# A change to a kernel

A Trainium2 kernel in raw Bass. Each change is traced through the code before it is run; then its result is given, and at the end why.

## The inputs

From the reference program:

~~~python
kernel_name = 'mk_xattn_ffn_d4_seqx_r4_f731e7'
~~~

The reference program's inputs, by name, type and shape:

~~~text
x: float32 [2, 1024, 256]
ctx_1024: float32 [2, 64, 256]
itok_BxS_8_8191: int32 [2, 1024]
itok_BxS2_1_8191: int32 [2, 64]
mask_BxSxS2_if1: int32 [2, 1024, 64]
L0_xattn_w_cq: float32 [256]
L0_xattn_b_cq: float32 []
L0_xattn_w_c: float32 [256]
L0_xattn_b_c: float32 []
L0_xattn_w_q: float32 [256]
L0_xattn_b_q: float32 []
L0_xattn_W_l: float32 [256, 1024]
L0_xattn_b_l: float32 [256]
L0_ffn_wqkv: float32 [2, 256, 1536]
L0_ffn_q_scale: float32 [2, 64]
L0_ffn_k_scale: float32 [2, 64]
L0_ffn_wo: float32 [2, 512, 256]
L0_ffn_ln_g: float32 [2, 256]
L0_ffn_ln_b: float32 [2, 256]
L0_ffn_w1: float32 [2, 256, 1364]
L0_ffn_b1: float32 [2, 1364]
L0_ffn_w2: float32 [2, 682, 256]
L0_ffn_b2: float32 [2, 256]
L1_ffn_w_router: float32 [8, 256]
L1_ffn_w_gate: float32 [512, 256]
L1_ffn_w_down: float32 [8, 256, 512]
L2_xattn_w_q: float32 [256, 256]
L2_xattn_b_q: float32 [256]
L2_xattn_w_k: float32 [256, 256]
L2_xattn_b_k: float32 [256]
L2_xattn_w_v: float32 [256, 256]
L2_xattn_b_v: float32 [256]
L2_xattn_w_o: float32 [256, 256]
L2_xattn_b_o: float32 [256]
L2_ffn_clip_x: float32 [1]
L2_ffn_clip_down: float32 [1]
L2_ffn_w_gate: float32 [704, 256]
L2_ffn_w_up: float32 [704, 256]
L2_ffn_w_down: float32 [256, 704]
L3_xattn_W_q: float32 [256, 256]
L3_xattn_W_k: float32 [256, 256]
L3_xattn_W_v: float32 [256, 256]
L3_xattn_W_o: float32 [256, 256]
L3_ffn_gate_w: float32 [256, 8]
L3_ffn_w1: float32 [8, 256, 512]
L3_ffn_w2: float32 [8, 512, 256]
~~~

## The kernel

This version passes the check below. Parts that the changes do not touch are left out, as marked.

~~~python
from contextlib import ExitStack
import numpy as np
import concourse.bass as bass
from concourse import mybir
ALU = mybir.AluOpType
ACT = mybir.ActivationFunctionType
AX = mybir.AxisListType
F32 = mybir.dt.float32
BF16 = mybir.dt.bfloat16
I32 = mybir.dt.int32
U32 = mybir.dt.uint32
P = 128
BATCH, SEQ, D = 2, 1024, 256
CTX = 64
DCH = D // P
TILES = SEQ // P
ALL_TILES = BATCH * TILES
EPS = 1e-5
MASKED = -1e30
# ... lines 20 to 22 left out
        self.sem, self.base, self.per = sem, LIFT, 0
# ... lines 24 to 26 left out
    def at(self, turn, k=1):
        return turn * self.per + (self.base + k)
    def before(self, turn, k=1):
# ... lines 30 to 32 left out
class Chain:
    def __init__(self, sem):
        self.sem = sem
    def begin(self, engine):
        self.engine, self.n = engine, 0
        engine.sem_clear(self.sem)
    def link(self, instruction):
        self.n += 1
        instruction.then_inc(self.sem, 1)
        self.engine.wait_ge(self.sem, self.n)
def memory(e, ctx, stage):
    return lambda name, shape, dt=F32: ctx.enter_context(e.nc.sbuf_tensor(f"{stage}_{name}", shape, dt))
def flat(ap):
    return ap.rearrange("p a b -> p (a b)")
def tile_of(buf, it, b):
    return flat(buf[:, bass.ds(it + b * TILES, 1), :])
# ... lines 49 to 57 left out
        self.scores_psum = new("scores_psum")
        self.max_ready = new("max_ready")
        self.probs_ready = new("probs_ready")
        self.probsT_psum = new("probsT_psum")
# ... lines 62 to 74 left out
        self.hT_ready = new("hT_ready")
        self.sq_ready = new("sq_ready")
        self.v_ready = new("v_ready")
# ... lines 78 to 91 left out
        self.h2_ready = new("h2_ready")
        self.h2T_psum = new("h2T_psum")
        self.h2T_ready = new("h2T_ready")
# ... lines 95 to 97 left out
        self.bias_ready = new("bias_ready")
        self.pT_act = new("pT_act")
        self.pT_dve = new("pT_dve")
        self.hid_psum = new("hid_psum")
        self.gate_ready = new("gate_ready")
        self.ff_ready = new("ff_ready")
# ... lines 104 to 126 left out
        self.v_psum = new("v_psum")
# ... lines 128 to 131 left out
        self.scaled = new("scaled")
# ... lines 133 to 136 left out
def build(nc, dram, out):
    with ExitStack() as ctx:
        def sem(name):
            return ctx.enter_context(nc.semaphore(name))
        e = Env(nc, dram, out)
        sb = lambda name, shape, dt=F32: ctx.enter_context(nc.sbuf_tensor(name, shape, dt))
        e.psum = ctx.enter_context(nc.psum_tensor("banks", [P, 8, 512], F32))
        e.ps = [e.psum[:, i, :] for i in range(8)]
# ... lines 145 to 147 left out
        e.ident = sb("ident", [P, P])
        e.ident_bf = sb("ident_bf", [P, P], BF16)
# ... lines 150 to 208 left out
GROUP = ALL_TILES // GROUPS
def group_stats_dve(e, v, g):
    s, dve, own = e.s, e.chain["dve"], slice(g * GROUP, (g + 1) * GROUP)
# ... lines 212 to 219 left out
def group_stats_pool(e, p, g):
    s, own = e.s, slice(g * GROUP, (g + 1) * GROUP)
# ... lines 222 to 232 left out
    for ch in range(DCH):
        mm = pe.transpose(e.ps[bank][:, ch * P:(ch + 1) * P], e.cs[:, b, ch * P:(ch + 1) * P], e.ident[:])
# ... lines 235 to 255 left out
def pipeline(engine, order, turns, width, item, first, step, cuts=None, wait=None, depth=3):
# ... lines 257 to 275 left out
def turns_of_tiles(engine, order, first, step, depth=3):
    pipeline(engine, order, TILES, 1, lambda it, n: it, first, step, depth=depth)
def tiles(engine, order, first, step, depth=3):
    pipeline(engine, order, TILES, BATCH, Tile, first, step, depth=depth)
# ... lines 280 to 288 left out
        sb = memory(e, ctx, "l0_ffn_in")
# ... lines 290 to 296 left out
        self.mask32 = sb("mask32", [P, 3, 2 * P])
# ... lines 298 to 301 left out
        sb = memory(e, ctx, "l0_xattn_in")
# ... lines 303 to 344 left out
def l0_xattn(e, given, ffn):
    nc, s, d, ps = e.nc, e.s, e.dram, e.ps
    with ExitStack() as ctx:
        sb = memory(e, ctx, "l0_xattn")
# ... lines 349 to 361 left out
        top = sb("top", [P, BATCH])
# ... lines 363 to 394 left out
        both = (s.c_kept, s.cT_kept, s.c_ready, s.cT_psum, s.cT_ready, s.scores_psum, s.max_ready, s.probsT_psum, s.probsT_ready,
                s.mix_ready, s.out_psum, s.x_done)
# ... lines 397 to 399 left out
        C_BANK, SCORES, MIX, MIX_T, OUT, PROBS_T = 0, 1, 2, 4, 6, 7
        pair_of = lambda buf, it: buf.rearrange("p (b t) n -> p b t n", b=BATCH)[:, :, bass.ds(it, 1), :].rearrange("p b t n -> p b (t n)")
        with nc.Block() as block:
            @block.tensor
            def _(pe):
# ... lines 405 to 421 left out
                def probs_transposed(it):
                    pe.wait_ge(s.probs_ready.sem, s.probs_ready.at(it, 2))
                    pe.wait_ge(s.probsT_ready.sem, s.probsT_ready.before(it))
                    pe.transpose(ps[PROBS_T][:, 0:P], flat(a[:]), e.ident[:]).then_inc(s.probsT_psum.sem, 1)
# ... lines 426 to 440 left out
                def project(it):
                    pe.wait_ge(s.x_done.sem, s.x_done.before(it))
                    for b in range(BATCH):
                        pe.wait_ge(s.mixT_ready.sem, s.mixT_ready.at(it, b + 1))
                        own = slice(b * D, (b + 1) * D)
# ... lines 446 to 470 left out
            def _(act_):
# ... lines 472 to 476 left out
                def exp(it):
                    act_.wait_ge(s.max_ready.sem, s.max_ready.at(it))
                    act_.wait_ge(s.probsT_psum.sem, s.probsT_psum.before(it))
                    for b in range(BATCH):
                        nc.scalar.activation(a[:, b, :], ps[SCORES][:, b * CTX:(b + 1) * CTX], ACT.Exp,
                                             bias=nmax[:, bass.ds(it + b * TILES, 1)],
                                             accum_out=a_sum[:, bass.ds(it + b * TILES, 1)]).then_inc(s.probs_ready.sem, 1)
# ... lines 484 to 509 left out
            def _(v):
# ... lines 511 to 518 left out
                def maxima(it):
                    v.wait_ge(s.scores_psum.sem, s.scores_psum.at(it))
                    v.tensor_reduce(nmax[:].rearrange("p (b t) -> p b t", b=BATCH)[:, :, bass.ds(it, 1)],
                                    ps[SCORES][:, 0:BATCH * CTX].rearrange("p (b n) -> p b n", b=BATCH), AX.X, ALU.max, negate=True)\
                     .then_inc(s.max_ready.sem, 1)
                def mixed(it):
# ... lines 525 to 566 left out
        with nc.Block() as block:
# ... lines 568 to 583 left out
            def _(act_):
                act_.wait_ge(s.max_ready.sem, s.max_ready.at(0, 2))
                for b in range(BATCH):
                    ex = nc.scalar.activation(b_att[:, b * TILES:(b + 1) * TILES], nmax[:, b * TILES:(b + 1) * TILES], ACT.Exp,
                                              bias=ngtop[:, b:b + 1], scale=-1.0, accum_out=b_att_sum[:, b:b + 1])
                ex.then_inc(s.probs_ready.sem, 1)
            @block.tensor
            def _(pe):
# ... lines 592 to 594 left out
                for b in range(BATCH):
                    for ch in range(DCH):
                        for t in range(TILES):
                            k = b * TILES + t
                            mm = pe.matmul(ps[1][:, b * DCH + ch:b * DCH + ch + 1], c_all[:, k, ch * P:(ch + 1) * P],
                                           b_att[:, k:k + 1], start=(b, ch, t) == (0, 0, 0), stop=t == TILES - 1,
                                           skip_group_check=True)
# ... lines 602 to 606 left out
        with nc.Block() as block:
            @block.scalar
            def _(act_):
                with act_.Fori(0, TILES) as it:
                    for b in range(BATCH):
                        act_.wait_ge(s.out_psum.sem, s.out_psum.before(it, b + 1))
                        nc.scalar.copy(flat(e.cT[:, b, :, :]), tile_of(cT_all, it, b)).then_inc(s.cT_ready.sem, 1)
# ... lines 614 to 635 left out
HEADS, DH = 8, 64
INNER = HEADS * DH
HID = int(D * 4 * 2 / 3)
FCH = -(-HID // P)
FPAIRS = FCH // 2
FW = [min(P, HID - j * P) for j in range(FCH)]
LAYERS = 2
HALF = TILES // 2
def slot_of(head):
    return head // 4 * 4 + head % 2 * 2 + head // 2 % 2
def in_slots(ap):
# ... lines 647 to 652 stand in the diff
    with ExitStack() as ctx:
        sb = memory(e, ctx, "l0_ffn")
        wqkv, wo, w2, all_cols, all_b2, qk_scale, shift, mask32 = (ffn.wqkv, ffn.wo, ffn.w2, ffn.all_cols, ffn.all_b2, ffn.qk_scale, ffn.shift, ffn.mask32)
        y = sb("y", [P, ALL_TILES, D])
        w1 = sb("w1", [P, DCH, 2 * HID])
# ... lines 658 to 665 stand in the diff
        hT = sb("hT", [P, BATCH, 2, DCH, P + 1])
        work = sb("work", [P, BATCH, HEADS, 2 * P])
        pT = sb("pT", [P, BATCH, 2 * HEADS, P])
        ss = sb("ss", [P, BATCH, 2 * HEADS])
        rn = sb("rn", [P, BATCH, 2 * HEADS])
# ... lines 671 to 677 stand in the diff
        rden = sb("att_rden", [P, BATCH, HEADS])
        rden_wide = sb("rden_wide", [P, INNER])
        rdenT = sb("rdenT", [P, 4, P])
# ... lines 681 to 692 left out
        with nc.Block() as block:
# ... lines 694 to 698 left out
            def _(p):
                p.memset(kT[:], 0.0)
                p.memset(vv[:], 0.0)
            @block.vector
            def _(v):
# ... lines 704 to 710 stand in the diff
        four = (s.ys_ready, s.yT_psum, s.hT_ready, s.qk_psum, s.v_psum, s.sq_ready, s.v_ready, s.ss_ready, s.norm_ready, s.q_norm_ready,
                s.rot_ready, s.qkT_psum, s.qT_ready, s.kT_ready, s.rden_ready, s.rden_wide, s.mixed_psum, s.mix_ready, s.mixT_psum,
                s.mixT_ready, s.out_psum, s.y1_ready, s.shift_psum, s.shift_var, s.shift_rstd, s.h2_ready, s.h2T_psum,
                s.h2T_ready, s.y1b_ready, s.ffn_out, s.y_done)
# ... lines 715 to 718 left out
        begin(4 * FPAIRS, s.hid_psum, s.gate_ready, s.ff_ready)
        class Item:
            def __init__(self, layer, i, q, opens=False, closes=False):
                self.opens, self.closes, self.q = opens and q < BATCH, closes, q
# ... lines 723 to 732 stand in the diff
                def item(at):
                    if at < 4:
                        return Item(layer, i, at, closes=closes)
                    return following and Item(*following, at - 4, crossing, closes or crossing)
# ... lines 737 to 759 left out
        with nc.Block() as block:
# ... lines 761 to 770 left out
            def _(p):
# ... lines 772 to 777 left out
                def norms(m):
                    p.wait_ge(s.ss_ready.sem, s.ss_ready.at(m.turn, m.k))
                    p.wait_ge(s.rot_ready.sem, s.rot_ready.at(m.turn, m.k - 2))
                    p.tensor_tensor(rn[:, m.b, HEADS:], ss[:, m.b, HEADS:], e.neg_half[:, 0:HEADS], ALU.pow).then_inc(s.norm_ready.sem, 1)
                def q_norms(m):
                    p.wait_ge(s.bias_ready.sem, s.bias_ready.at(m.turn, 4 * (m.k - 2)))
                    p.tensor_tensor(rn[:, m.b, 0:HEADS], ss[:, m.b, 0:HEADS], e.neg_half[:, 0:HEADS], ALU.pow)\
                     .then_inc(s.q_norm_ready.sem, 1)
                def widened(m):
                    p.wait_ge(s.rden_ready.sem, s.rden_ready.at(m.turn, m.k))
                    p.wait_ge(s.mixT_psum.sem, s.mixT_psum.at(m.turn, m.k - 1))
                    p.tensor_tensor(rden_wide[:].rearrange("p (h x) -> p h x", x=DH), rden[:, m.b, :].unsqueeze(2).broadcast_to((P, HEADS, DH)),
                                    e.ones[:, 0:1].unsqueeze(2).broadcast_to((P, HEADS, DH)), ALU.mult).then_inc(s.rden_wide.sem, 1)
# ... lines 791 to 802 left out
                def step(old, now, new, after):
# ... lines 804 to 815 left out
                    if old and old.closes and old.q == 3:
                        rstd_of(old.i, 3)
                layers(p, pool, lambda layer: None, first, step)
            @block.tensor
# ... lines 820 to 839 stand in the diff
                        mm.then_inc((s.qk_psum if n == 1 else s.v_psum).sem, 1)
                def qk_transposed(m):
                    pe.wait_ge(s.rot_ready.sem, s.rot_ready.at(m.turn, m.k))
                    for n, bank in enumerate((Q_T, K_T)):
                        for j in range(4):
                            mm = pe.transpose(ps[:, bank, j * P:(j + 1) * P],
# ... lines 846 to 881 stand in the diff
                                h = 2 * j + n
                                mm = pe.matmul(ps[n * DH:(n + 1) * DH, MIXED, j * P:(j + 1) * P], vv[:, m.b, c, h * DH:(h + 1) * DH],
                                               pT[:, m.b, 2 * slot_of(h) + c, :], start=(j, c) == (0, 0), stop=c == 1, skip_group_check=True)
                    mm.then_inc(s.mixed_psum.sem, 1)
                def attention_out(m):
                    pe.wait_ge(s.mix_ready.sem, s.mix_ready.at(m.turn, m.k))
                    for j in range(4):
                        mm = pe.matmul(ps[:, OUT, 0:D], oT[:, j, :],
                                       wo[:, bass.ds(m.layer, 1), j, :].rearrange("p l n -> p (l n)"), start=j == 0, stop=j == 3)
                    mm.then_inc(s.out_psum.sem, 1)
# ... lines 892 to 896 left out
                def h2_transposed(m):
                    pe.wait_ge(s.h2_ready.sem, s.h2_ready.at(m.turn, m.k))
                    for ch in range(DCH):
                        mm = pe.transpose(ps[:, H2_T, ch * P:(ch + 1) * P], h2[:, m.b, ch * P:(ch + 1) * P], e.ident[:])
                    mm.then_inc(s.h2T_psum.sem, 1)
                def ffn_up(m, pair):
                    if pair == 0:
                        pe.wait_ge(w1_loaded, m.layer * 16 + 16)
                        pe.wait_ge(s.h2T_ready.sem, s.h2T_ready.at(m.turn, m.k))
                    if pair == 1:
                        pe.wait_ge(s.y_done.sem, s.y_done.at(m.turn, m.k - 1))
                    if pair == 2:
                        pe.wait_ge(s.ff_ready.sem, s.ff_ready.at(m.turn, FPAIRS * (m.k - 1) + 1))
                    for j in (2 * pair, 2 * pair + 1):
                        for n in range(2):
                            at, to = n * HID + j * P, (2 * (j % 2) + n) * P
                            for ch in range(DCH):
                                mm = pe.matmul(ps[0:FW[j], HIDDEN[pair], to:to + P], w1[:, ch, at:at + FW[j]],
                                               h2T[:, ch, m.b, :], start=(j % 2, n, ch) == (0, 0, 0), stop=ch == DCH - 1,
                                               skip_group_check=True)
                    mm.then_inc(s.hid_psum.sem, 1)
                def ffn_down(m, pair):
                    pe.wait_ge(s.ff_ready.sem, s.ff_ready.at(m.turn, FPAIRS * (m.k - 1) + max(pair, 1) + 1))
                    for j in (2 * pair, 2 * pair + 1):
                        mm = pe.matmul(ps[:, DOWN, 0:D], ff[0:FW[j], j, :],
                                       w2[0:FW[j], bass.ds(m.layer, 1), j, :].rearrange("p l n -> p (l n)"),
                                       start=j == 0, stop=j == FCH - 1, skip_group_check=True)
                    if pair == FPAIRS - 1:
                        mm.then_inc(s.ffn_out.sem, 1)
# ... lines 926 to 963 stand in the diff
                def columns(layer):
                    at = layer * HALF
                    a.wait_ge(s.ff_ready.sem, s.ff_ready.at(at, 0))
                    act.link(nc.scalar.copy(cols[:, 2 * DCH:], flat(all_cols[:, bass.ds(layer, 1), 2 * DCH:])))
                def norm_columns(m):
                    act.link(nc.scalar.copy(cols[:, 0:2 * DCH], flat(all_cols[:, bass.ds(m.layer, 1), 0:2 * DCH])))
                    a.wait_ge(s.y1b_ready.sem, s.y1b_ready.at(m.turn, m.k - 1))
                    act.link(nc.scalar.copy(b2[:], flat(all_b2[:, bass.ds(m.layer, 1), :])))
                def copy_hT(m):
                    a.wait_ge(s.yT_psum.sem, s.yT_psum.at(m.turn, m.k))
                    a.wait_ge(s.v_psum.sem, s.v_psum.at(m.turn, m.k - 2))
# ... lines 975 to 982 stand in the diff
                    nc.scalar.activation(flat(pT[:, m.b, 0:HEADS, :]), flat(ps[:, Q:K + 1, :]), ACT.Square)\
                      .then_inc(s.sq_ready.sem, 1)
                def copy_v(m):
                    a.wait_ge(s.v_psum.sem, s.v_psum.at(m.turn, m.k))
                    a.wait_ge(s.mixed_psum.sem, s.mixed_psum.at(m.turn, m.k - 2))
                    nc.scalar.copy(vv[:, m.b, m.odd, :], ps[:, V, :]).then_inc(s.v_ready.sem, 1)
                def copy_qT(m):
                    a.wait_ge(s.qkT_psum.sem, s.qkT_psum.at(m.turn, m.k))
                    a.wait_ge(s.scores_psum.sem, s.scores_psum.at(m.turn, 4 * (m.k - 2)))
                    nc.scalar.copy(flat(qT[:, m.b, :, :]), ps[:, Q_T, :]).then_inc(s.qT_ready.sem, 1)
                def probs(m):
# ... lines 994 to 1008 stand in the diff
                    nc.scalar.copy(flat(rdenT[:]), ps[:, RDEN_T, :]).then_inc(s.mixT_ready.sem, 1)
                def affine_h2T(m):
                    a.wait_ge(s.h2T_psum.sem, s.h2T_psum.at(m.turn, m.k))
                    a.wait_ge(s.hid_psum.sem, s.hid_psum.at(m.turn, FPAIRS * (m.k - 2)))
                    for ch in range(DCH):
                        cp = nc.scalar.activation(h2T[:, ch, m.b, :], ps[:, H2_T, ch * P:(ch + 1) * P], ACT.Identity,
                                                  scale=cols[:, ch:ch + 1], bias=cols[:, DCH + ch:DCH + ch + 1])
                    cp.then_inc(s.h2T_ready.sem, 1)
                def gates(m, pair):
                    a.wait_ge(s.hid_psum.sem, s.hid_psum.at(m.turn, FPAIRS * (m.k - 1) + pair + 1))
                    a.wait_ge(s.ff_ready.sem, s.ff_ready.at(m.turn, FPAIRS * (m.k - 2) + pair + 1))
                    for j in (2 * pair, 2 * pair + 1):
                        col, of = 2 * DCH + FCH + j, (2 * (j % 2) + 1) * P
                        g = nc.scalar.activation(gate[0:FW[j], j, :], ps[0:FW[j], HIDDEN[pair], of:of + P],
                                                 ACT.Gelu, bias=cols[0:FW[j], col:col + 1])
                    g.then_inc(s.gate_ready.sem, 1)
                def load_table(func):
                    act.link(nc.scalar.activation(unused[:], zero, func))
# ... lines 1027 to 1055 stand in the diff
                def tables(layer):
                    v.wait_ge(rot_loaded, layer * 16 + 16)
                    for part in range(2):
# ... lines 1059 to 1062 left out
                def take_y(m):
                    v.wait_ge(s.y_done.sem, s.y_done.at(m.turn, m.k - 16))
                    v.wait_ge(s.y1_ready.sem, s.y1_ready.at(m.turn, m.k - 2))
                    v.tensor_copy(ys[:, m.b, :], tile_of(y, m.t, m.b)).then_inc(s.ys_ready.sem, 1)
# ... lines 1067 to 1073 left out
                def norms(m):
                    v.wait_ge(s.sq_ready.sem, s.sq_ready.at(m.turn, m.k))
                    v.wait_ge(s.q_norm_ready.sem, s.q_norm_ready.at(m.turn, m.k - 2))
                    dve.link(v.tensor_reduce(ss[:, m.b, :], flat(pT[:, m.b, 0:HEADS, :]).rearrange("p (h x) -> p h x", x=DH), AX.X, ALU.add))
                    v.tensor_scalar(ss[:, m.b, :], ss[:, m.b, :], 1e-24, None, ALU.max).then_inc(s.ss_ready.sem, 1)
                def rotate_cos(m):
                    qk, w, table = rotary_parts(m)
                    v.wait_ge(s.sq_ready.sem, s.sq_ready.at(m.turn, m.k))
                    v.wait_ge(s.probsT_psum.sem, s.probsT_psum.at(m.turn, 4 * (m.k - 2)))
                    v.tensor_tensor(w[0], qk, table[0], ALU.mult)
                def rotate_sin(m):
                    qk, w, table = rotary_parts(m)
                    hx = DH // 2
                    v.tensor_tensor(w[1][:, :, :, 0:hx], qk[:, :, :, hx:DH], table[1][:, :, :, 0:hx], ALU.mult)
                    dve.link(v.tensor_tensor(w[1][:, :, :, hx:DH], qk[:, :, :, 0:hx], table[1][:, :, :, hx:DH], ALU.mult))
                def rotate_sum(m):
                    _, w, _ = rotary_parts(m)
                    dve.link(v.tensor_tensor(w[0], w[0], w[1], ALU.add))
# ... lines 1092 to 1096 left out
                def copy_kT(m):
                    v.wait_ge(s.qkT_psum.sem, s.qkT_psum.at(m.turn, m.k))
                    v.wait_ge(s.scores_psum.sem, s.scores_psum.at(m.turn, 4 * (m.k - 2)))
                    v.tensor_copy(kT[:, m.b, :, m.odd, :], ps[:, K_T, :].rearrange("p (j n) -> p j n", j=4))\
                     .then_inc(s.kT_ready.sem, 1)
# ... lines 1102 to 1118 stand in the diff
                    v.reciprocal(in_heads(rden[:, m.b, :]), in_slots(den[:, m.b, :])).then_inc(s.rden_ready.sem, 1)
                def mix(m):
                    v.wait_ge(s.mixT_ready.sem, s.mixT_ready.at(m.turn, m.k))
                    v.wait_ge(s.mixed_psum.sem, s.mixed_psum.at(m.turn, m.k))
                    v.wait_ge(s.out_psum.sem, s.out_psum.at(m.turn, m.k - 1))
                    v.tensor_tensor(flat(oT[:]), ps[:, MIXED, :], flat(rdenT[:]), ALU.mult).then_inc(s.mix_ready.sem, 1)
                def add_attention(m):
# ... lines 1126 to 1134 left out
                    v.tensor_tensor(y1[:, m.b, m.odd, :], ps[:, OUT, 0:D], ys[:, m.b, :], ALU.add).then_inc(s.y1_ready.sem, 1)
                def shifted_stats(m):
                    v.wait_ge(s.y1_ready.sem, s.y1_ready.at(m.turn, m.k))
                    v.bn_stats(bn2[:, m.b, 0, :], y1[:, m.b, m.odd, 0:P])
                    v.wait_ge(s.shift_psum.sem, s.shift_psum.at(m.turn, m.k))
                    dve.link(v.bn_stats(bn2[:, m.b, 1, :], ps[:, SHIFTED, D:D + P]))
                    dve.link(v.bn_aggr(mv2[:, m.b, :], flat(bn2[:, m.b, :, :])))
                    v.tensor_scalar(ve2[:, m.b:m.b + 1], mv2[:, m.b, 1:2], EPS, None, ALU.add).then_inc(s.shift_var.sem, 1)
                def normalise_h2(m):
                    v.wait_ge(s.shift_rstd.sem, s.shift_rstd.at(m.turn, m.k))
                    v.wait_ge(s.h2T_psum.sem, s.h2T_psum.at(m.turn, m.k - 2))
                    v.tensor_scalar(h2[:, m.b, 0:P], y1[:, m.b, m.odd, 0:P], mv2[:, m.b, 0:1], rstd2[:, m.b:m.b + 1], ALU.subtract, ALU.mult)
                    v.tensor_scalar(h2[:, m.b, P:D], ps[:, SHIFTED, D:D + P], mv2[:, m.b, 0:1], rstd2[:, m.b:m.b + 1], ALU.subtract, ALU.mult)\
                     .then_inc(s.h2_ready.sem, 1)
                def gated(m, pair):
                    v.wait_ge(s.gate_ready.sem, s.gate_ready.at(m.turn, FPAIRS * (m.k - 1) + pair + 1))
# ... lines 1151 to 1156 left out
                    ins.then_inc(s.ff_ready.sem, 1)
                def add_ffn(m):
# ... lines 1159 to 1161 left out
                    v.tensor_tensor(tile_of(to, m.t, m.b), ps[:, DOWN, 0:D], y1b[:, m.b, :], ALU.add).then_inc(s.y_done.sem, 1)
                def stats_of(i, q):
                    m = Item(LAYERS - 1, i, q)
                    k = m.t + m.b * TILES
                    v.wait_ge(s.y_done.sem, s.y_done.at(m.turn, m.k))
                    dve.link(v.memset(e.bn[:, m.b, :], 0.0))
                    dve.link(v.bn_stats(e.bn[:, m.b, :], tile_of(e.x, m.t, m.b)))
                    dve.link(v.bn_aggr(e.mv[:, m.b, :], e.bn[:, m.b, :]))
                    v.tensor_tensor(flat(e.mean_var[:, bass.ds(k, 1), :]), e.mv[:, m.b, :], e.zero_eps[:], ALU.add).then_inc(s.ln_var.sem, 1)
                def first(new):
# ... lines 1172 to 1211 stand in the diff
                        stats_of(old.i, 3)
                layers(v, dve, lambda layer: None, first, step)
        end(turns, *four, s.scores_psum, s.probs_ready, s.probsT_psum, s.bias_ready, s.pT_act, s.pT_dve, s.hid_psum, s.gate_ready, s.ff_ready)
# ... lines 1215 to 1222 left out
def l1_xattn(e, *following):
    nc, s, ps = e.nc, e.s, e.ps
    dve = e.chain["dve"]
    with ExitStack() as ctx:
        sb = memory(e, ctx, "l1_xattn")
        first_mask = sb("first_mask", [P, CTX])
        mask = sb("causal", [P, TILES, CTX], BF16)
# ... lines 1230 to 1237 left out
        with nc.Block() as block:
# ... lines 1239 to 1243 left out
            def _(pe):
# ... lines 1245 to 1248 left out
                def scores(it):
                    for b in range(BATCH):
                        pe.wait_ge(s.cT_ready.sem, s.cT_ready.at(it, b + 1))
                        pe.wait_ge(s.probs_ready.sem, s.probs_ready.before(it, b + 1))
                        pe.matmul(ps[2 + b][:, 0:CTX], e.ident_bf[:], flat(mask[:, bass.ds(it, 1), :]), start=True, stop=False)
                        for ch in range(DCH):
                            mm = pe.matmul(ps[2 + b][:, 0:CTX], e.cT[:, b, ch, :], e.ctxT[:, ch, b, :], start=False, stop=ch == DCH - 1)
                        mm.then_inc(s.scores_psum.sem, 1)
                def probs_transposed(it):
                    pe.wait_ge(s.probs_ready.sem, s.probs_ready.at(it, 2))
                    pe.wait_ge(s.probsT_ready.sem, s.probsT_ready.before(it))
                    pe.transpose(ps[4][:, 0:P], flat(a[:]), e.ident[:]).then_inc(s.probsT_psum.sem, 1)
                def mix(it):
                    pe.wait_ge(s.probsT_ready.sem, s.probsT_ready.at(it))
                    for b in range(BATCH):
                        own = slice(b * CTX, (b + 1) * CTX)
# ... lines 1265 to 1280 left out
            def _(act_):
                def copy(it):
                    for b in range(BATCH):
                        copy_cT(e, act_, it, b, b, s.scores_psum)
                def exp(it):
                    for b in range(BATCH):
                        act_.wait_ge(s.max_ready.sem, s.max_ready.at(it, b + 1))
                        act_.wait_ge(s.probsT_psum.sem, s.probsT_psum.before(it))
                        act_.wait_ge(s.mix_ready.sem, s.mix_ready.before(it, b + 1))
                        nc.scalar.activation(a[:, b, :], ps[2 + b][:, 0:CTX], ACT.Exp, bias=nmax[:, b:b + 1],
                                             accum_out=den[:, b:b + 1]).then_inc(s.probs_ready.sem, 1)
                def copy_aT(it):
                    act_.wait_ge(s.probsT_psum.sem, s.probsT_psum.at(it))
                    act_.wait_ge(s.mix_psum.sem, s.mix_psum.before(it, 2))
                    nc.scalar.copy(aT[:], ps[4][:, 0:P]).then_inc(s.probsT_ready.sem, 1)
# ... lines 1296 to 1307 left out
            def _(v):
# ... lines 1309 to 1311 left out
                v.tensor_copy(mask[:, 0, :], first_mask[:]).then_inc(s.mask_ready.sem, 1)
# ... lines 1313 to 1315 left out
                def maxima(it):
                    for b in range(BATCH):
                        v.wait_ge(s.scores_psum.sem, s.scores_psum.at(it, b + 1))
                        v.wait_ge(s.probs_ready.sem, s.probs_ready.before(it, b + 1))
                        v.tensor_reduce(nmax[:, b:b + 1], ps[2 + b][:, 0:CTX], AX.X, ALU.max, negate=True)\
                         .then_inc(s.max_ready.sem, 1)
# ... lines 1322 to 1353 left out
MCH = MOE_HID // P
CAPACITY = -(-BATCH * SEQ * 5 // (EXPERTS * 4))
CHOICES = 2
ITEMS = ALL_TILES * CHOICES
# ... lines 1358 to 1366 left out
    at = np.cumsum([0] + [len(r) for r in rows])
# ... lines 1368 to 1370 left out
        sb = memory(e, ctx, stage + "_in")
# ... lines 1372 to 1382 left out
        sb = memory(e, ctx, stage)
# ... lines 1384 to 1394 left out
def route(e, ctx, stage, given, plan, n_tiles, w_gate=None):
    nc, s, ps = e.nc, e.s, e.ps
    dve = e.chain["dve"]
    sb = memory(e, ctx, stage)
# ... lines 1399 to 1411 left out
    top = sb("top", [P, CHOICES, ALL_TILES])
# ... lines 1413 to 1421 left out
    slot = sb("slot", [P, ITEMS])
# ... lines 1423 to 1425 left out
    low = sb("low", [P, ITEMS])
# ... lines 1427 to 1437 left out
    LOGITS, SUMS, PLACES, HIDDEN = 2, 3, 4, 5
# ... lines 1439 to 1632 left out
    nc, s, ps = e.nc, e.s, e.ps
    n_tiles, rows, pairs = DROPPING_TILES, plan.rows, plan.pairs
    hT = memory(e, ctx, stage)("hT", [P, 2, MCH, P])
    gathered = [e.dma_sem(f"{stage}_gathered{t}") for t in range(n_tiles)]
    scattered = e.dma_sem(f"{stage}_scattered")
    OUT = 3
# ... lines 1639 to 1689 left out
        self.turn, self.j, self.k = turn, j, j + 1
def own_experts(e, ctx, stage, plan, n_tiles, up_weight, down_weight):
    nc, s, ps = e.nc, e.s, e.ps
    dve = e.chain["dve"]
    sb = memory(e, ctx, stage)
# ... lines 1695 to 1879 left out
PARTS = 3
XH, XD = 16, 16
class Xattn(Ahead):
    def __init__(self, e, ctx, name, biased, before=None):
        sb = memory(e, ctx, name + "in")
# ... lines 1885 to 1902 left out
def cross_attention(e, name, biased, sink, given, *following):
    nc, s, ps = e.nc, e.s, e.ps
    dve = e.chain["dve"]
    with ExitStack() as ctx:
        sb = memory(e, ctx, name)
# ... lines 1908 to 1913 left out
        qT = sb("qT", [P, BATCH, DCH, P])
        V1 = sb("V1", [P, BATCH, HALF_XH, 2, XD + 1])
        MIX = XH * (XD + 1)
        probs = sb("probs", [P, BATCH, XH, CTX])
        probsT = sb("probsT", [P, BATCH, HALF_XH, P])
        top = sb("top", [P, BATCH, XH])
# ... lines 1920 to 1937 left out
            mask = sb("mask", [P, ALL_TILES, CTX], BF16)
# ... lines 1939 to 2036 left out
        BANKS = 4
# ... lines 2038 to 2069 left out
                def probs_transposed(m):
                    pe.wait_ge(s.probs_ready.sem, s.probs_ready.at(m.it, m.k))
                    for j in range(XH // 2):
                        mm = pe.transpose(ps[BANKS * m.b + 2 + j // 4][:, (j % 4) * P:(j % 4 + 1) * P],
                                          probs[:, m.b, 2 * j:2 * j + 2, :].rearrange("p h n -> p (h n)"), e.ident[:])
                    mm.then_inc(s.probsT_psum.sem, 1)
# ... lines 2076 to 2169 left out
                def maxima(m):
                    v.wait_ge(s.scores_psum.sem, s.scores_psum.at(m.it, m.k))
                    dve.link(v.tensor_reduce(top[:, m.b, :], scores_of(m), AX.X, ALU.max))
# ... lines 2173 to 2232 left out
        sb = memory(e, ctx, "l2_ffn_in")
# ... lines 2234 to 2238 left out
    nc, s, ps = e.nc, e.s, e.ps
# ... lines 2240 to 2243 left out
        sb = memory(e, ctx, "l2_ffn")
# ... lines 2245 to 2423 left out
                def copy(m):
                    act_.wait_ge(s.cT_psum.sem, s.cT_psum.at(m.turn, m.k))
                    act_.wait_ge(s.hidden_psum.sem, s.hidden_psum.before(m.turn, QCH * m.k))
                    nc.scalar.copy(xqT[:, m.slot, :, :, :].rearrange("p b c n -> p (b c n)"), ps[m.slot]).then_inc(s.cT_ready.sem, 1)
# ... lines 2428 to 2591 left out
    half = np.arange(0, DH, 2, dtype=one)
# ... lines 2593 to 2595 left out
    scale = base[None] ** ((t - SEQ // 2) / one(P // 2))[:, None]
    cos, sin = np.cos(freqs), np.sin(freqs)
    both = lambda w: np.stack([w * scale, w / scale], 1)
# ... lines 2599 to 2631 left out
    own, before, none = np.where(k <= q, 0, MASKED), np.where(k >= q, 0, MASKED), np.full((P, P), MASKED)
# ... lines 2633 to 2675 left out
~~~

## The check

Each version is built for the chip and then run in the instruction-level simulator with its race detector on. The run must end, and the outputs must be finite and agree with the reference within bounds. A version can fail by a data race, a semaphore race, a deadlock, NaN or inf, wrong values, a read of memory that it has not written, or a refusal by the build. The simulator fills memory that was never written with NaN and refuses most reads of bytes that still belong to an earlier tile. The race detector takes semaphore waits and drains, with what follows from them, as order. Queue order serves between TensorE's matmuls and transposes, except in the row-tile case below; on another engine it does not order a compute instruction's write after an earlier compute instruction's read, whatever the distance. It also counts as data races, when nothing orders them, two engines on one PSUM bank and 32-partition quadrant, reads included; two matmuls from different row tiles of one tiling mode into one bank and quadrant; and two Pool instructions in which different Q7 cores both read or both write the same 16 partitions, the cores being counted from each operand's start partition. A wait on an engine's compute instruction covers its earlier compute instructions. Most reads of SBUF or PSUM bytes last written under another tensor's name are refused, padding included.

## Change 1, to the kernel above

~~~diff
--- before.py
+++ after.py
@@ -647,6 +647,7 @@
     return ap.rearrange("p (g n a) -> p g a n", g=2, n=2)
 def in_heads(ap):
     return ap.rearrange("p (g a n) -> p g a n", g=2, n=2)
+HUGE = 3e38
 def l0_ffn(e, ffn):
     nc, s, d, ps = e.nc, e.s, e.dram, e.psum
     dve, act, pool = (e.chain[n] for n in ("dve", "act", "pool"))
@@ -658,8 +659,8 @@
         cols = sb("layer_cols", [P, 2 * DCH + 2 * FCH])
         b2 = sb("layer_b2", [P, D])
         rot = sb("rot", [P, 2, TILES, 2, DH])
-        mask_even = sb("mask_even", [P, HALF, 2 * P], BF16)
-        mask_odd = sb("mask_odd", [P, 2 * P], BF16)
+        mask_even = sb("mask_even", [P, HALF, 2 * P])
+        mask_now = sb("mask_now", [P, 2 * P])
         zero = e.zero_eps[:, 0:1]
         unused = sb("unused", [P, 1])
         ys = sb("ys", [P, BATCH, D])
@@ -671,7 +672,6 @@
         qT = sb("qT", [P, BATCH, 4, P])
         kT = sb("kT", [P, BATCH, 4, 2, P])
         vv = sb("vv", [P, BATCH, 2, INNER])
-        top = sb("att_top", [P, BATCH, HEADS])
         scale = sb("att_scale", [P, BATCH, HEADS])
         bias = sb("att_bias", [P, BATCH, HEADS])
         den = sb("att_den", [P, BATCH, HEADS])
@@ -704,7 +704,6 @@
                 for k in range(ALL_TILES):
                     v.tensor_scalar(y[:, k, :], e.x[:, k, :], e.mean_var[:, k, 0:1], e.rstd[:, k:k + 1], ALU.subtract, ALU.mult)
                 v.wait_ge(ffn.loaded, ffn.all)
-                v.tensor_copy(mask_odd[:], mask32[:, 2, :])
                 for i in range(HALF):
                     v.tensor_copy(mask_even[:, i, :], mask32[:, min(i, 1), :])
         turns = LAYERS * HALF
@@ -723,10 +722,10 @@
                 self.layer, self.i, self.turn = layer, i, layer * HALF + i
                 self.odd, self.b, self.k = q // 2, q % 2, q + 1
                 self.t = i * 2 + self.odd
-        Q, K, V = 1, 2, 3
+        Q, K = 0, 1
         Q_T, K_T = 0, 1
-        RDEN_T, MIXED, OUT, SHIFTED, H2_T = 4, 5, 4, 4, 5
-        HIDDEN, DOWN, Y_T = (6, 7, 6), 7, 6
+        SCORES, RDEN_T, MIXED, OUT, SHIFTED, H2_T = 2, 2, 3, 4, 4, 5
+        V, HIDDEN, DOWN, Y_T = 6, (6, 7, 6), 7, 7
         def layers(engine, order, columns, first, step):
             def turn(layer, i, following, crossing=False, closes=False):
                 order.begin(engine)
@@ -820,20 +819,17 @@
             def _(pe):
                 pe.wait_ge(ffn.loaded, ffn.all)
                 def y_transposed(m):
-                    pe.wait_ge(s.ff_ready.sem, s.ff_ready.at(m.turn, FPAIRS * (m.k - 3)))
+                    pe.wait_ge(s.ff_ready.sem, s.ff_ready.at(m.turn, FPAIRS * (m.k - 4) + 2))
                     pe.wait_ge(s.hT_ready.sem, s.hT_ready.at(m.turn, m.k - 1))
                     pe.wait_ge(s.ys_ready.sem, s.ys_ready.at(m.turn, m.k))
                     for ch in range(DCH):
-                        mm = pe.transpose(ps[:, Y_T, ch * P:(ch + 1) * P], ys[:, m.b, ch * P:(ch + 1) * P], e.ident[:])
+                        mm = pe.transpose(ps[:, Y_T, D + ch * P:D + (ch + 1) * P], ys[:, m.b, ch * P:(ch + 1) * P], e.ident[:])
                     mm.then_inc(s.yT_psum.sem, 1)
                 def qkv(m, n):
                     if n == 0:
                         pe.wait_ge(s.hT_ready.sem, s.hT_ready.at(m.turn, m.k))
-                        pe.wait_ge(s.pT_act.sem, s.pT_act.at(m.turn, 2 * (m.k - 1)))
-                    if n == 1:
-                        pe.wait_ge(s.pT_dve.sem, s.pT_dve.at(m.turn, 2 * (m.k - 1)))
                     for ch in range(DCH):
-                        mm = pe.matmul(ps[:, Q + n, :], hT[:, m.b, m.odd, ch, 1 - ch:P + 1 - ch],
+                        mm = pe.matmul(ps[:, (Q, K, V)[n], :], hT[:, m.b, m.odd, ch, 1 - ch:P + 1 - ch],
                                        wqkv[:, bass.ds(m.layer, 1), ch, n * INNER:(n + 1) * INNER].rearrange("p l n -> p (l n)"),
                                        start=ch == 0, stop=ch == DCH - 1)
                     if n > 0:
@@ -846,36 +842,33 @@
                                               work[:, m.b, 2 * n + j // 2, (j % 2) * P:(j % 2 + 1) * P], e.ident[:])
                     mm.then_inc(s.qkT_psum.sem, 1)
                 def scores(m):
-                    pe.wait_ge(s.v_ready.sem, s.v_ready.at(m.turn, m.k))
                     pe.wait_ge(s.qT_ready.sem, s.qT_ready.at(m.turn, m.k))
                     pe.wait_ge(s.kT_ready.sem, s.kT_ready.at(m.turn, m.k))
-                    mask = (mask_odd[:].unsqueeze(1) if m.odd else mask_even[:, bass.ds(m.i, 1), :]).broadcast_to((P, 2, 2 * P))
                     for g in range(2):
-                        for n in range(2):
-                            pe.matmul(ps[:, 2 * g + n, :], e.ident_bf[:], mask, start=True, stop=True)
+                        if g == 1:
+                            pe.wait_ge(s.h2T_ready.sem, s.h2T_ready.at(m.turn, m.k - 1))
                         for half in range(2):
                             for n in range(2):
                                 own, j = slice(n * DH, (n + 1) * DH), 2 * g + half
-                                mm = pe.matmul(ps[:, 2 * g + n, half * 2 * P:(half + 1) * 2 * P], qT[own, m.b, j, :],
-                                               flat(kT[own, m.b, j, :, :]), start=False, stop=True, skip_group_check=True)
+                                mm = pe.matmul(ps[:, SCORES + 2 * g + n, half * 2 * P:(half + 1) * 2 * P], qT[own, m.b, j, :],
+                                               flat(kT[own, m.b, j, :, :]), start=True, stop=True, skip_group_check=True)
                                 if half == 1:
                                     mm.then_inc(s.scores_psum.sem, 1)
                 def probs_transposed(m):
                     for j in range(4):
                         pe.wait_ge(s.probs_ready.sem, s.probs_ready.at(m.turn, 4 * (m.k - 1) + j + 1))
                         for n in range(4):
-                            mm = pe.transpose(ps[:, j, n * P:(n + 1) * P],
+                            mm = pe.transpose(ps[:, SCORES + j, n * P:(n + 1) * P],
                                               work[:, m.b, 2 * j + n // 2, (n % 2) * P:(n % 2 + 1) * P], e.ident[:])
                         mm.then_inc(s.probsT_psum.sem, 1)
                 def mixed(m):
+                    pe.wait_ge(s.pT_dve.sem, s.pT_dve.at(m.turn, 2 * m.k))
                     pe.wait_ge(s.rden_wide.sem, s.rden_wide.at(m.turn, m.k))
-                    pe.wait_ge(s.h2_ready.sem, s.h2_ready.at(m.turn, m.k - 1))
                     for j in range(4):
                         mm = pe.transpose(ps[:, RDEN_T, j * P:(j + 1) * P], rden_wide[:, j * P:(j + 1) * P], e.ident[:])
                     mm.then_inc(s.mixT_psum.sem, 1)
-                    pe.wait_ge(s.h2T_ready.sem, s.h2T_ready.at(m.turn, m.k - 1))
+                    pe.wait_ge(s.v_ready.sem, s.v_ready.at(m.turn, m.k))
                     pe.wait_ge(s.pT_act.sem, s.pT_act.at(m.turn, 2 * m.k))
-                    pe.wait_ge(s.pT_dve.sem, s.pT_dve.at(m.turn, 2 * m.k))
                     for j in range(4):
                         for c in range(2):
                             for n in range(2):
@@ -926,38 +919,40 @@
                 def first(new):
                     y_transposed(new)
                 def step(old, now, new, after):
+                    if now:
+                        scores(now)
                     if new:
                         qkv(new, 0)
-                    if now:
-                        mixed(now)
-                    if new:
                         qkv(new, 1)
                     if now:
-                        attention_out(now)
+                        probs_transposed(now)
                     if new:
                         qkv(new, 2)
                     if now:
+                        mixed(now)
+                    if old:
+                        if new:
+                            pe.wait_ge(s.v_ready.sem, s.v_ready.at(new.turn, new.k))
+                        ffn_up(old, 0)
+                    if now:
+                        attention_out(now)
+                    if old:
+                        ffn_up(old, 1)
+                    if now:
                         shifted(now)
                     if old:
-                        ffn_up(old, 0)
-                        ffn_up(old, 1)
-                    if now:
-                        h2_transposed(now)
-                    if old:
                         ffn_up(old, 2)
-                    if new:
-                        qk_transposed(new)
-                    if old:
                         ffn_down(old, 0)
                     if after:
                         y_transposed(after)
                     if new:
-                        scores(new)
+                        qk_transposed(new)
                     if old:
                         ffn_down(old, 1)
+                    if now:
+                        h2_transposed(now)
+                    if old:
                         ffn_down(old, 2)
-                    if new:
-                        probs_transposed(new)
                 layers(pe, e.chain["pe"], lambda layer: None, first, step)
             @block.scalar
             def _(a):
@@ -975,8 +970,8 @@
                     if m.opens:
                         a.wait_ge(s.hT_ready.sem, s.hT_ready.at(m.turn, m.k - 2))
                         act.link(nc.scalar.copy(hT[:, m.b, 0, 1, 0:1], zero))
-                    nc.scalar.copy(hT[:, m.b, m.odd, :, 1:P + 1], ps[:, Y_T, 0:D].rearrange("p (c n) -> p c n", c=DCH))
-                    nc.scalar.copy(hT[:, m.b, 1 - m.odd, 1, 0:1], ps[:, Y_T, D - 1:D]).then_inc(s.hT_ready.sem, 1)
+                    nc.scalar.copy(hT[:, m.b, m.odd, :, 1:P + 1], ps[:, Y_T, D:2 * D].rearrange("p (c n) -> p c n", c=DCH))
+                    nc.scalar.copy(hT[:, m.b, 1 - m.odd, 1, 0:1], ps[:, Y_T, 2 * D - 1:2 * D]).then_inc(s.hT_ready.sem, 1)
                 def squares(m):
                     a.wait_ge(s.qk_psum.sem, s.qk_psum.at(m.turn, m.k))
                     a.wait_ge(s.mixed_psum.sem, s.mixed_psum.at(m.turn, m.k - 2))
@@ -994,15 +989,14 @@
                     for slot in range(HEADS):
                         if slot % 2 == 0:
                             a.wait_ge(s.bias_ready.sem, s.bias_ready.at(m.turn, 4 * (m.k - 1) + slot // 2 + 1))
-                        ex = nc.scalar.activation(work[:, m.b, slot, :], ps[:, slot // 2, (slot % 2) * 2 * P:(slot % 2 + 1) * 2 * P],
-                                                  ACT.Exp, bias=bias[:, m.b, slot:slot + 1], scale=scale[:, m.b, slot:slot + 1],
+                        ex = nc.scalar.activation(work[:, m.b, slot, :], work[:, m.b, slot, :], ACT.Exp, bias=bias[:, m.b, slot:slot + 1], scale=-1.0,
                                                   accum_out=den[:, m.b, slot:slot + 1])
                         if slot % 2:
                             ex.then_inc(s.probs_ready.sem, 1)
                 def copy_pT(m):
-                    for j in range(2):
+                    for j in range(2, 4):
                         a.wait_ge(s.probsT_psum.sem, s.probsT_psum.at(m.turn, 4 * (m.k - 1) + j + 1))
-                        nc.scalar.copy(flat(pT[:, m.b, 4 * j:4 * j + 4, :]), ps[:, j, :]).then_inc(s.pT_act.sem, 1)
+                        nc.scalar.copy(flat(pT[:, m.b, 4 * j:4 * j + 4, :]), ps[:, SCORES + j, :]).then_inc(s.pT_act.sem, 1)
                 def copy_rdenT(m):
                     a.wait_ge(s.mixT_psum.sem, s.mixT_psum.at(m.turn, m.k))
                     a.wait_ge(s.mix_ready.sem, s.mix_ready.at(m.turn, m.k - 1))
@@ -1027,29 +1021,30 @@
                 def first(new):
                     copy_hT(new)
                 def step(old, now, new, after):
-                    if now and now.opens and now.q == 0:
-                        norm_columns(now)
+                    if now:
+                        if now.opens and now.q == 0:
+                            norm_columns(now)
+                        probs(now)
+                    if new:
+                        squares(new)
                     if now:
                         copy_pT(now)
+                    if new:
+                        copy_v(new)
+                    if now:
                         copy_rdenT(now)
                     load_table(ACT.Gelu)
-                    if new:
-                        squares(new)
-                        copy_v(new)
                     if old:
                         gates(old, 0)
                         gates(old, 1)
-                    if now:
-                        affine_h2T(now)
-                    if old:
                         gates(old, 2)
-                    if new:
-                        copy_qT(new)
+                    load_table(ACT.Exp)
                     if after:
                         copy_hT(after)
                     if new:
-                        load_table(ACT.Exp)
-                        probs(new)
+                        copy_qT(new)
+                    if now:
+                        affine_h2T(now)
                 layers(a, act, columns, first, step)
             @block.vector
             def _(v):
@@ -1102,17 +1097,22 @@
                 def maxima(m):
                     v.wait_ge(s.q_norm_ready.sem, s.q_norm_ready.at(m.turn, m.k))
                     v.wait_ge(s.probs_ready.sem, s.probs_ready.at(m.turn, 4 * (m.k - 2)))
-                    v.tensor_scalar(in_slots(scale[:, m.b, :]), in_heads(rn[:, m.b, 0:HEADS]), float(DH) ** 0.5, None, ALU.mult)
-                    for j in range(4):
-                        v.wait_ge(s.scores_psum.sem, s.scores_psum.at(m.turn, 4 * (m.k - 1) + j + 1))
-                        heads = slice(2 * j, 2 * j + 2)
-                        dve.link(v.tensor_reduce(top[:, m.b, heads], ps[:, j, :].rearrange("p (n x) -> p n x", n=2), AX.X, ALU.max))
-                        v.scalar_tensor_tensor(bias[:, m.b, heads], top[:, m.b, heads], -1.0, scale[:, m.b, heads],
-                                               ALU.mult, ALU.mult).then_inc(s.bias_ready.sem, 1)
-                def copy_pT(m):
-                    for j in range(2, 4):
-                        v.wait_ge(s.probsT_psum.sem, s.probsT_psum.at(m.turn, 4 * (m.k - 1) + j + 1))
-                        v.tensor_copy(flat(pT[:, m.b, 4 * j:4 * j + 4, :]), ps[:, j, :]).then_inc(s.pT_dve.sem, 1)
+                    dve.link(v.tensor_scalar(in_slots(scale[:, m.b, :]), in_heads(rn[:, m.b, 0:HEADS]), -float(DH) ** 0.5, None, ALU.mult))
+                    if m.q == 0:
+                        dve.link(v.tensor_copy(mask_now[:], flat(mask_even[:, bass.ds(m.i, 1), :])))
+                    mask = mask32[:, 2, :] if m.odd else mask_now[:]
+                    for slot in range(HEADS):
+                        if slot % 2 == 0:
+                            v.wait_ge(s.scores_psum.sem, s.scores_psum.at(m.turn, 4 * (m.k - 1) + slot // 2 + 1))
+                            v.wait_ge(dve.sem, dve.n)
+                        own = ps[:, SCORES + slot // 2, (slot % 2) * 2 * P:(slot % 2 + 1) * 2 * P]
+                        low = v.tensor_tensor_reduce(work[:, m.b, slot, :], own, mask, scale[:, m.b, slot:slot + 1], HUGE, ALU.add, ALU.min,
+                                                     accum_out=bias[:, m.b, slot:slot + 1])
+                        if slot % 2:
+                            low.then_inc(s.bias_ready.sem, 1)
+                def copy_pT(m, j):
+                    v.wait_ge(s.probsT_psum.sem, s.probsT_psum.at(m.turn, 4 * (m.k - 1) + j + 1))
+                    v.tensor_copy(flat(pT[:, m.b, 4 * j:4 * j + 4, :]), ps[:, SCORES + j, :]).then_inc(s.pT_dve.sem, 1)
                 def reciprocals(m):
                     v.wait_ge(s.probs_ready.sem, s.probs_ready.at(m.turn, 4 * m.k))
                     v.wait_ge(s.rden_wide.sem, s.rden_wide.at(m.turn, m.k - 2))
@@ -1172,40 +1172,39 @@
                     take_y(new)
                 def step(old, now, new, after):
                     if now:
+                        maxima(now)
+                        copy_pT(now, 0)
                         reciprocals(now)
-                        copy_pT(now)
+                        copy_pT(now, 1)
                     if new and new.opens and new.q == 0:
                         tables(new.layer)
+                    if new:
+                        rotate_cos(new)
+                        norms(new)
+                        rotate_sin(new)
                     if now:
                         mix(now)
                     if new:
-                        rotate_cos(new)
-                    if now:
-                        add_attention(now)
-                    if new:
-                        norms(new)
-                    if now:
-                        shifted_stats(now)
-                    if new:
-                        rotate_sin(new)
-                    if now:
-                        normalise_h2(now)
+                        rotate_sum(new)
                     if old:
                         gated(old, 0)
                     if new:
-                        rotate_sum(new)
                         scale_k(new)
+                    if now:
+                        add_attention(now)
+                        shifted_stats(now)
                     if old:
                         gated(old, 1)
                     if after:
                         take_y(after)
+                    if now:
+                        normalise_h2(now)
                     if old:
                         gated(old, 2)
+                    if old and old.closes and old.q > 0:
+                        stats_of(old.i, old.q - 1)
                     if new:
                         copy_kT(new)
-                        maxima(new)
-                    if old and old.closes and old.q > 0:
-                        stats_of(old.i, old.q - 1)
                     if old:
                         add_ffn(old)
                     if old and old.closes and old.q == 3:
~~~

### Trace

1. The hunks in order.
   - `HUGE = 3e38` is new.
   - `mask_even` becomes fp32, `mask_odd` goes, `mask_now` comes, and `top` goes together with its reduce.
   - The setup copy into `mask_odd` goes.
   - Banks: Q,K move to 0,1; SCORES takes 2..5; RDEN_T is 2, MIXED 3, OUT/SHIFTED 4, H2_T 5; V is 6; HIDDEN is (6,7,6); DOWN is 7; Y_T is 7.
   - `y_transposed` writes columns 256..511 with a new `ff_ready` count. `qkv` loses its `pT_act`/`pT_dve` waits.
   - `scores` loses the mask matmuls and the `v_ready` wait, and gains `h2T_ready` at g == 1. `mixed` trades its waits.
   - PE, ACT and DVE steps are reordered: scores to probabilities now belong to `now`.
   - `copy_hT` reads columns 256..511. `probs` works in place on `work` with scale -1.
   - `copy_pT` moves j=2,3 to ACT and j=0,1 to DVE. `maxima` uses `tensor_tensor_reduce`.

2. Masks. `mask_now` is copied from `mask_even` at q == 0 through `dve.link` before use. q == 1 uses the same bytes, and odd items read `mask32[:, 2, :]`, which setup waits for with `ffn.loaded`. Every byte has a writer under its own name.

3. The new reduce. `own` is PSUM and `mask` is SBUF, so only one tensor input is in PSUM; the output is SBUF fp32. The result is (score + mask) times minus the scale, and the accumulator takes the min from 3e38. `probs` then computes exp(-work + bias), where bias is the negated maximum. A masked entry is +8e30 times rn, below 3e38 for ordinary norms, and its exp is 0. The algebra holds. Whether the builder takes an AP for that scale is not printed. `scale` is linked before the first use.

4. Banks 0 and 1. `scores(now)` waits for `qT_ready` and `kT_ready` of now, so the readers of Q_T and K_T are done before `qkv(new, 0)` writes bank 0. `qk_transposed(new)` waits for `rot_ready`. DVE `norms` waited for `sq_ready` earlier in its order, so ACT's `squares` has left banks 0 and 1. No conflict shows here.

5. Banks 2 to 5. Banks 2 and 3 were last read by `copy_rdenT` and `mix` of the previous item. PE's `attention_out` waited on `mix_ready`, and `mix` waited on `mixT_ready`, so both are clear. Bank 4 was last read by `normalise_h2` (`h2_ready`, waited in `h2_transposed`). Bank 5 is guarded by `h2T_ready.at(m.turn, m.k - 1)`. In `mixed`, `pT_dve` at 2k covers DVE's copies of banks 2 and 3, and `pT_act` at 2k covers ACT's copies of 4 and 5 before MIXED and OUT are written. These hold.

6. Bank 6. `qkv(new, 2)` writes V after the previous `ffn_down(…, 2)`, which waited for all three `gated` calls. `ffn_up(old, 0)` waits for `v_ready` of new. `ffn_up(old, 2)` waits for `ff_ready` at 3(k-1)+1, so gating of pair 0 has read bank 6. Bank 6 is ordered.

7. Bank 7, before the transpose. Take a middle trip with old.k = 1, now.k = 2, new.k = 3, after.k = 4. HID = 682, FCH = 6, FPAIRS = 3. `ffn_up(old, 1)` fills all 512 columns. `y_transposed(after)` waits for `ff_ready` at 3*(4-4)+2 = 2, so `gated(old, 0)` and `gated(old, 1)` are complete, and the hidden values are consumed. That edge is right.

8. Bank 7, after the transpose. PE order is `ffn_down(old, 0)`, `y_transposed(after)`, `qk_transposed(new)`, `ffn_down(old, 1)`, `h2_transposed(now)`, `ffn_down(old, 2)`. ACT reads `ps[:, Y_T, D:2 * D]` in `copy_hT(after)` once `yT_psum` reaches 4. Can PE write bank 7 during that read? `ffn_down(old, 1)` writes `ps[:, DOWN, 0:D]`, the same bank on all four quadrants. It waits for `ff_ready` at 3*0+max(1,1)+1 = 2, already met before the transpose. The other wait in between is `rot_ready` for new.k = 3; DVE issues `scale_k(new)` before `gated(old, 1)` and before `take_y(after)`, whose `ys_ready` the transpose itself needed. So neither wait can depend on the ACT read. The `hT_ready` of after is awaited only by the next step's `qkv`. Nothing orders the PE write with the ACT read.

9. Do disjoint columns excuse it? The Trainium skill's page "PSUM — Partial Sum Buffer" says that two engines on one bank and quadrant collide whichever columns they touch, and asks for guards by bank and quadrant. Columns 0..255 against 256..511 therefore do not help. The old layout put Y_T in bank 6 and DOWN in bank 7, which kept these two apart.

10. A second pair follows: DVE's `add_ffn(old)` reads `ps[:, DOWN, 0:D]` after `ffn_out`. ACT's `copy_hT(after)` reads the same bank, and no printed wait ties them. Lines 1159 to 1161 are left out, so this pair is weaker than step 8, whose argument needs none of them.

11. Accumulation in bank 7. `ffn_down` has `start=j == 0` only, at pair 0. The transposes land between pair 0 and pair 1. The same page states that a `first_mm` write clears the bits of the whole bank on its quadrants. The fp32 transposes repeatedly reuse banks whose bits are set and still have to overwrite, so they must start a group. Then j = 2 with `start=False` finds clear bits and overwrites the sum of j = 0 and 1. The result is a finite but wrong FFN output wherever `after` exists.

12. Deadlock. PE's `scores(now)` needs `h2T_ready` of the previous item, issued at the end of ACT's previous step. DVE's `mix(now)` follows `rotate_sin(new)`, which needs only `qkv(new, 1)`, ahead of `mixed` on PE. `attention_out` waits for `mix`, and `add_attention` comes later on DVE. `normalise_h2(now)` follows `take_y(after)`, and PE transposes after before h2. No cycle appears. The pool step's order is partly left out.

13. Weighing. Two faults stand: the unordered PE write and ACT read on bank 7, and the lost partial sum. The first is met in the first step having both old and after, as soon as the race detector compares the two accesses. The second shows only when outputs are compared. A builder refusal of the new reduce is possible but not shown. The forecast is a data race on bank 7 between `copy_hT(after)` and `ffn_down(old, 1)`.

Verdict before the run: it fails with a data race (chance of passing: 6 in 100).

### Result

The version failed with a data race.

~~~text
PsumBankConflict: PSUM bank conflict (core 0): Activation READ(banks) and the earlier PE WRITE(banks) both use PSUM bank 7, partitions 0-31, and nothing orders them: the earlier instruction is PE instruction #500 and engine Activation is only synchronized with PE instructions through #487.
Prior Instruction I-2021 :  PE Matmult wait:S[ff_ready]>=R[PE_tmp_2018] out=[dt.float32@banks_set+3584:[[4096, 128], [1, 256]]] in=[dt.float32@l0_ffn_in_w2_set+1024:[[3072, 128], [1, 256]], dt.float32@l0_ffn_ff_set+512:[[768, 128], [1, 128]]] start_tensor_calc=False stop_tensor_calc=False tile_size=(128, 128) tile_position=(0, 0) 
Current Instruction I-4209 : ACT TensorCopy wait:S[v_psum]>=R[Activation_tmp_4206] out=[dt.float32@l0_ffn_hT_set+775:[[1032, 128], [129, 2], [1, 128]]] in=[dt.float32@banks_set+3840:[[4096, 128], [1, 256]]] 
~~~

## Trying a fix

Step 8 found this fault. Matmult I-2021, PE #500, is `ffn_down(old, 1)` at bank 7's byte 3584; TensorCopy I-4209 is `copy_hT(after)` at 3840, with Activation synchronized only through #487. Bank 6 also mends step 11's lost sum. `norm_columns` gets a missing wait after `affine_h2T`.

~~~diff
--- before.py
+++ after.py
@@ -726,5 +726,5 @@
         Q_T, K_T = 0, 1
         SCORES, RDEN_T, MIXED, OUT, SHIFTED, H2_T = 2, 2, 3, 4, 4, 5
-        V, HIDDEN, DOWN, Y_T = 6, (6, 7, 6), 7, 7
+        V, HIDDEN, DOWN, Y_T = 6, (6, 7, 6), 7, 6
         def layers(engine, order, columns, first, step):
             def turn(layer, i, following, crossing=False, closes=False):
@@ -820,5 +820,6 @@
                 pe.wait_ge(ffn.loaded, ffn.all)
                 def y_transposed(m):
-                    pe.wait_ge(s.ff_ready.sem, s.ff_ready.at(m.turn, FPAIRS * (m.k - 4) + 2))
+                    pe.wait_ge(s.ff_ready.sem, s.ff_ready.at(m.turn, FPAIRS * (m.k - 3)))
+                    pe.wait_ge(s.v_ready.sem, s.v_ready.at(m.turn, m.k - 1))
                     pe.wait_ge(s.hT_ready.sem, s.hT_ready.at(m.turn, m.k - 1))
                     pe.wait_ge(s.ys_ready.sem, s.ys_ready.at(m.turn, m.k))
@@ -962,4 +963,5 @@
                     act.link(nc.scalar.copy(cols[:, 2 * DCH:], flat(all_cols[:, bass.ds(layer, 1), 2 * DCH:])))
                 def norm_columns(m):
+                    a.wait_ge(s.h2T_ready.sem, s.h2T_ready.at(m.turn, m.k - 1))
                     act.link(nc.scalar.copy(cols[:, 0:2 * DCH], flat(all_cols[:, bass.ds(m.layer, 1), 0:2 * DCH])))
                     a.wait_ge(s.y1b_ready.sem, s.y1b_ready.at(m.turn, m.k - 1))
~~~

The transposes move to bank 6 and wait for `gated(old, 2)` and `copy_v(new)`; the next V matmul waits for `hT_ready`. Bank 7 keeps one uninterrupted sum. The longer wait passes through `normalise_h2(now)`, whose inputs come from earlier PE work, so no cycle is seen. The added column wait covers a write after a read. Left-out Pool lines and other reordered buffers that the first stop hid remain the risk. Chance of passing: 72 in 100.

The patched version passed the check.

The pass confirms that the patch cures the collision: bank 7 holds no transpose between the down products. The patched version was not run on a chip. I-2021 is `ffn_down(old, 2)`, j = 4, and 3584 counts fp32 elements, not bytes. `Y_T` gives up its place in bank 7. By the printed waits, keeping bank 7 but issuing `y_transposed(after)` before `ffn_down(old, 0)`, and making PE wait for the `hT_ready` of after between the two, would also keep this copy apart from the down products; that was not run. No run tests the `norm_columns` wait alone; calling it "missing" leans on left-out pipeline lines.

## Why change 1 failed

The deciding rule is the check's on PSUM bank and quadrant, shared by the Trainium skill's page "PSUM — Partial Sum Buffer": disjoint columns still collide. A TensorE write overlapping a ScalarE read there harms a chip too. Before the change, `y_transposed` waited in bank 6 for `FPAIRS * (m.k - 3)` gatings, and the next writer of bank 6 came after a later `hT_ready` wait.

The trace in hindsight. The forecast was right. Step 8 decided it.

Step 8 is false in "is awaited only by the next step's `qkv`": `y_transposed` also waits, with `s.hT_ready.at(m.turn, m.k - 1)`. That wait too comes in the next step, so the finding stands.

Step 12 is false in "which needs only `qkv(new, 1)`": before `rotate_sin`, `rotate_cos` and `norms` wait for `sq_ready`, from ACT's `squares`.

Step 13 names `ffn_down(old, 1)`, where the run stopped at the later `ffn_down(old, 2)`. Both are unordered with the copy.

Step 8's `rot_ready` producer and step 10 rest on left-out lines. Step 11's transpose flag is inferred and its lost sum is not shown by a run; the patched version has no transpose in bank 7 between the pairs. The result settles the builder's acceptance of the reduce.

To carry over. When a change moves a PSUM region into a bank that another product uses, check the reads and writes of the moved region against every access of another engine to that bank, reads included, by bank and quadrant rather than by column. Each such pair needs a wait that orders it.
